# A change to a kernel

A Trainium2 kernel in raw Bass. Each change is traced through the code before it is run; then its result is given, and at the end why.

## The inputs

From the reference program:

~~~python
kernel_name = 'mk_early_fusion_d2_tok_img768_r4_1d703c'
~~~

The reference program's inputs, by name, type and shape:

~~~text
x: float32 [32, 3, 128, 128]
txt: float32 [32, 32, 192]
L0_tok_weight: float32 [192, 3, 16, 16]
L0_tok_move_bias: float32 [3]
L0_attn_Wq: float32 [192, 192]
L0_attn_bq: float32 [192]
L0_attn_Wk: float32 [192, 192]
L0_attn_bk: float32 [192]
L0_attn_Wv: float32 [192, 192]
L0_attn_bv: float32 [192]
L0_attn_Wo: float32 [192, 192]
L0_attn_bo: float32 [192]
L0_ffn_slots: float32 [64, 192]
L0_ffn_scale: float32 [64]
L0_ffn_fc1_weight: float32 [64, 192, 768]
L0_ffn_fc1_bias: float32 [64, 768]
L0_ffn_fc2_weight: float32 [64, 768, 192]
L0_ffn_fc2_bias: float32 [64, 192]
L0_ffn_norm_weight: float32 [192]
L1_attn_Wq: float32 [192, 192]
L1_attn_Wk: float32 [192, 192]
L1_attn_Wv: float32 [192, 192]
L1_ffn_Wr: float32 [192, 8]
L1_ffn_W1: float32 [8, 192, 768]
L1_ffn_b1: float32 [8, 768]
L1_ffn_W2: float32 [8, 768, 192]
L1_ffn_b2: float32 [8, 192]
~~~

## The kernel

This version passes the check below. Parts that the changes do not touch are left out, as marked.

~~~python
from contextlib import ExitStack
import itertools
import numpy as np
import concourse.bass as bass
from concourse import mybir
F32 = mybir.dt.float32
BF16 = mybir.dt.bfloat16
F32R = mybir.dt.float32r
ALU = mybir.AluOpType
ACT = mybir.ActivationFunctionType
AX = mybir.AxisListType
B = 32
T_IMG, T_TXT = 64, 32
T = T_IMG + T_TXT
D = 192
HALF = D // 2
# ... lines 17 to 19 left out
NH, DH = 12, 16
HH = NH // 2
HPAD = 32
HG = 128 // HPAD
NG = NH // HG
TB = T // HPAD
def head_at(r, s):
    return HH * (s // 2) + 2 * r + s % 2
# ... lines 28 to 50 left out
UNROLL = 4
def item(eng, sem, b, per=1):
    eng.wait_ge(sem, b * per + per)
def reused(eng, sem, b, depth, per=1):
    if not isinstance(b, int) or b >= depth:
        eng.wait_ge(sem, b * per - (depth - 1) * per)
def steps(eng, n, stages, unroll=UNROLL, depth=UNROLL):
    last = max(lag for _, lag in stages)
    first = -(-(last + depth) // unroll) * unroll
    for t in range(first):
        for stage, lag in stages:
            if t >= lag:
                stage(t - lag, (t - lag) % unroll)
    end = n // unroll
    with eng.Fori(first // unroll, end) as j:
        for u in range(unroll):
            for stage, lag in stages:
                stage(j * unroll + (u - lag), (u - lag) % unroll)
    for t in range(end * unroll, n + last):
        for stage, lag in stages:
            if t - lag < n:
                stage(t - lag, (t - lag) % unroll)
def few_steps(n, stages, unroll=2):
    for t in range(n + max(lag for _, lag in stages)):
        for stage, lag in stages:
            if 0 <= t - lag < n:
                stage(t - lag, (t - lag) % unroll)
# ... lines 78 to 89 left out
def build(nc, A):
    with ExitStack() as ctx:
        g = Prog(nc)
        def sem(name):
            return ctx.enter_context(nc.semaphore(name))
# ... lines 95 to 100 left out
        g.s_const = sem("s_const")
        g.stats = sb("stats", [T, B, 6])
        g.rstd = sb("rstd", [T, B])
        g.nmr = sb("nmr", [T, B])
# ... lines 105 to 112 left out
        g.s_e, g.s_hi, g.s_lo, g.s_top, g.s_b1r = (sem(n) for n in ("s_e", "s_hi", "s_lo", "s_top", "s_b1r"))
        g.s_x = [sem(f"s_x{i}") for i in range(NX)]
        g.s_add = sem("s_add")
        g.s_ring = [sem(f"s_ring{i}") for i in range(NU)]
        psum = ctx.enter_context(nc.psum_tensor("psum", [128, 8, 512], F32))
        g.ps = psum
        with ExitStack() as lists:
            def small(name, shape):
                return lists.enter_context(nc.sbuf_tensor(name, shape, F32))
            with ExitStack() as layer0:
# ... lines 123 to 126 left out
                g.slT = small0("slT", [HALF, 2, NS])
                with ExitStack() as weights:
                    def weight(name, shape):
                        return weights.enter_context(nc.sbuf_tensor("a_" + name, shape, F32))
                    g.a0 = dict(wqk=weight("wqk", [HALF + 1, 2, 2 * D]), wv=weight("wv", [HALF + 1, 2, D]),
                                wo=weight("wo", [128, 2, D]), bo=weight("bo", [T, D]), hmask=weight("hmask", [HALF, 2]),
# ... lines 133 to 149 left out
def layernorm_scale(eng_v, eng_s, g, s):
    st = g.stats
    mean, half_diff, var, sq = (g.lnt[:, i, :] for i in range(4))
    if eng_v is not None:
        v = eng_v
        v.tensor_tensor(mean, st[:, :, 1], st[:, :, 4], ALU.add).then_inc(s, 1)
        v.tensor_tensor(half_diff, st[:, :, 1], st[:, :, 4], ALU.subtract).then_inc(s, 1)
# ... lines 157 to 163 left out
        v.reciprocal(g.rstd[:, :], sq).then_inc(s, 1)
        v.wait_ge(s, 8)
        v.scalar_tensor_tensor(g.nmr[:, :], mean, -0.5, g.rstd[:, :], ALU.mult, ALU.mult).then_inc(s, 1)
# ... lines 167 to 170 left out
def expert_weights(nc, g, held):
# ... lines 172 to 175 left out
    full = {n: g.flat[:, at:at + size[n]] for n, at in zip(names, itertools.accumulate(size.values(), initial=0))}
# ... lines 177 to 193 left out
def load_attention0(sp, A, g):
    w = g.a0
    sp.dma_start(w["sl"][:, :], A["slots"]).then_inc(g.s_slw, 16)
    sp.dma_start(w["sl_scale"][:, :], A["slot_scale"].unsqueeze(1)).then_inc(g.s_slw, 16)
    sp.dma_start(g.nw[:, :], A["norm_w"].unsqueeze(0).broadcast_to([T, D])).then_inc(g.s_slw, 16)
    sp.dma_start(w["wqk"][0:HALF, :, :], A["a0_wqk"][0:D, :].rearrange("(k p) n -> p k n", k=2)).then_inc(g.s_w0, 16)
    sp.dma_start(w["wqk"][HALF:HALF + 1, 1, :], A["a0_wqk"][D:D + 1, :]).then_inc(g.s_w0, 16)
    sp.dma_start(w["wv"][0:HALF, :, :], A["a0_wv"][0:D, :].rearrange("(k p) n -> p k n", k=2)).then_inc(g.s_w0, 16)
    sp.dma_start(w["wv"][HALF:HALF + 1, 1, :], A["a0_wv"][D:D + 1, :]).then_inc(g.s_w0, 16)
    sp.dma_start(w["wo"][:, :, :], A["a0_wo"].rearrange("(c p) n -> p c n", c=2)).then_inc(g.s_w0, 16)
    sp.dma_start(w["bo"][:, :], A["a0_bo"].unsqueeze(0).broadcast_to([T, D])).then_inc(g.s_w0, 16)
    sp.dma_start(w["hmask"][:, :], A["head_mask"]).then_inc(g.s_w0, 16)
def embed(nc, A, g):
# ... lines 207 to 212 left out
    with ExitStack() as ctx:
        def sem(name):
            return g.phase_sem(name)
# ... lines 216 to 225 left out
        s_w, s_txt = sem("e_w"), sem("e_txt")
        s_x = [sem(f"e_x{c}") for c in range(NCH)]
        s_ones, s_wsign, s_wabs, s_sfps, s_sf = (sem(n) for n in ("e_ones", "e_wsign", "e_wabs", "e_sfps", "e_sf"))
        s_sign, s_row, s_edge, s_tile, s_out, s_stats, s_ln = (
            sem(n) for n in ("e_sign", "e_row", "e_edge", "e_tile", "e_out", "e_stats", "e_ln"))
# ... lines 231 to 246 left out
        def _(pool):
            pool.memset(ones[:, :], 1.0 / KP).then_inc(s_ones, 1)
            pool.wait_ge(s_w, 48)
            for c in range(NCH):
# ... lines 251 to 255 left out
                pool.tensor_tensor(tok, tok, keep[:, :].unsqueeze(2).broadcast_to([128, KC, CH // 8]),
# ... lines 257 to 270 left out
        def _(pe):
# ... lines 272 to 277 left out
            with pe.Fori(0, NCH) as c:
                item(pe, s_edge, c)
                for u in range(TPC):
                    pe.wait_ge(s_out, c * (2 * TPC) + 2 * (u + 1))
                    for k in range(KC):
                        mm = pe.matmul(g.ps[:, u, 0:D], x_sign[:, k, bass.ds(c * CH + u * 128, 128)],
# ... lines 284 to 286 left out
        def _(v):
# ... lines 288 to 291 left out
            def scale_tiles(c):
                for u in range(TPC):
                    v.wait_ge(s_tile, c * TPC + u + 1)
                    for i in range(2):
                        b = c * (2 * TPC) + 2 * u + i
                        v.tensor_tensor(g.h[0:T_IMG, bass.ds(b, 1), :],
                                        g.ps[64 * i:64 * i + 64, u, 0:D].unsqueeze(1),
                                        sf[64 * i:64 * i + 64, :].unsqueeze(1), ALU.mult).then_inc(s_out, 1)
            v.wait_ge(s_txt, 16)
            with v.Fori(0, NCH) as c:
                scale_tiles(c)
                v.wait_ge(s_out, c * SPC + (SPC + 2 * TPC))
                for i in range(SPC):
                    v.bn_stats(g.stats[:, bass.ds(c * SPC + i, 1), :].rearrange("p a s -> p (a s)"),
                               g.h[:, bass.ds(c * SPC + i, 1), :].rearrange("p a d -> p (a d)")).then_inc(s_stats, 1)
            v.wait_ge(s_stats, B)
            layernorm_scale(v, None, g, s_ln)
def attention0(nc, A, g):
    with ExitStack() as ctx:
        def sem(name):
            return g.phase_sem("a_" + name)
        def sb(name, shape, dt=F32):
            return ctx.enter_context(nc.sbuf_tensor("a_" + name, shape, dt))
        wqk, wv, wo, bo, hmask, sl, sl_scale = (
            g.a0[n] for n in ("wqk", "wv", "wo", "bo", "hmask", "sl", "sl_scale"))
        xn = sb("xn", [T, 2, D])
        xT = sb("xT", [HALF + 1, 2, 2, T])
        qT = sb("qT", [HALF, 2, 2, T])
        kT = sb("kT", [HALF, 2, 2, 2, T])
        vv = sb("vv", [T, 4, NH, HPAD])
        p = sb("p", [T, 2, NH, T])
        pT = sb("pT", [T, NG, HG, T])
        oT = sb("oT", [128, 2, T])
        turned = sb("turned", [128, NG, TB, HPAD])
        recip = sb("recip", [128, NG, TB])
        packed = sb("packed", [128, TB, HG, DH])
        sl_junk = sb("sl_junk", [NS, D])
        sl_n = sb("sl_n", [NS, 4])
# ... lines 330 to 344 stand in the diff
        bank_pT = [g.ps[0:T, 6 + r % 2, 0:HG * T] for r in range(NG)]
        block = ctx.enter_context(nc.Block())
        @block.sync
        def _(sp):
            for u in range(NU):
                load_unit(sp, A, g, u)
        @block.gpsimd
        def _(pool):
            pool.memset(vv[:, :, :, :], 1.0).then_inc(s_vset, 1)
# ... lines 354 to 364 stand in the diff
            act.activation(sl_junk[:, :], sl[:, :], ACT.Square, accum_out=sl_n[:, 0:1]).then_inc(s_sl, 1)
            act.wait_ge(s_sl, 1)
            act.activation(sl_n[:, 1:2], sl_n[:, 0:1], ACT.Sqrt).then_inc(s_slroot, 1)
            act.wait_ge(s_vset, 1)
            act.wait_ge(s_w, 7 * 16)
            def x_copy(b, i):
                item(act, s_xTp, b)
# ... lines 372 to 384 stand in the diff
                act.activation(vv[:, i, :, 0:DH],
                               bank_x[0:T, 2 * T:2 * T + D].rearrange("p (h d) -> p h d", d=DH), ACT.Copy).then_inc(s_vs, 1)
# ... lines 387 to 411 stand in the diff
                hb = g.h[:, bass.ds(b, 1), :]
                v.tensor_tensor(hb, bank_out.unsqueeze(1), hb, ALU.add).then_inc(s_res, 1)
                v.wait_ge(s_res, b + 1)
                v.bn_stats(g.stats[:, bass.ds(b, 1), :].rearrange("p a s -> p (a s)"),
                           hb.rearrange("p a d -> p (a d)")).then_inc(s_st, 1)
            def maximum(b, i):
                item(v, s_sc, b)
                v.tensor_reduce(mx[:, i % 2, :].rearrange("p (r h) -> p r h", r=NG), scores, AX.X, ALU.max).then_inc(s_mx, 1)
            def subtract(b, i):
                item(v, s_mx, b)
                reused(v, s_pTp, b, 2, NG)
                v.tensor_tensor(p[:, i % 2, :, :].rearrange("p (r h) t -> p r h t", r=NG), scores,
                                mx[:, i % 2, :].rearrange("p (r h) -> p r h", r=NG).unsqueeze(3).broadcast_to([T, NG, HG, T]),
                                ALU.subtract).then_inc(s_sub, 1)
            def divide(b, i):
                item(v, s_oTp, b)
                reused(v, s_op, b, 1)
                v.transpose(turned[:, :, :, :].rearrange("p r n lane -> p (r n lane)"),
                            bank_oT.rearrange("p r t -> p (r t)")).then_inc(s_sum, 1)
                v.wait_ge(s_sum, 3 * b + 1)
                v.reciprocal(recip[:, :, :], turned[:, :, :, DH]).then_inc(s_sum, 1)
                v.wait_ge(s_sum, 3 * b + 2)
                v.tensor_tensor(packed[:, :, 0:NG, :], turned[:, :, :, 0:DH].rearrange("p r n d -> p n r d"),
                                recip[:, :, :].rearrange("p r n -> p n r").unsqueeze(3).broadcast_to([128, TB, NG, DH]),
                                ALU.mult).then_inc(s_sum, 1)
                v.wait_ge(s_sum, 3 * b + 3)
                v.transpose(oT[:, :, :].rearrange("p c (n lane) -> p n c lane", lane=HPAD),
                            packed[:, :, :, :].rearrange("p n (c r) d -> p n c (r d)", c=2)).then_inc(s_oTs, 1)
            v.memset(packed[:, :, NG, :], 0.0)
            v.wait_ge(s_slroot, 1)
            v.tensor_scalar(sl_n[:, 2:3], sl_n[:, 1:2], EPS, None, ALU.max).then_inc(s_sl, 1)
            v.wait_ge(s_sl, 2)
            v.reciprocal(sl_n[:, 3:4], sl_n[:, 2:3]).then_inc(s_sl, 1)
            v.wait_ge(s_sl, 3)
# ... lines 446 to 452 stand in the diff
        def _(pe):
            pe.wait_ge(g.s_const, 16)
            pe.wait_ge(s_sl, 4)
            for k in range(2):
                mm = pe.transpose(slT_ps[:, k, :], sl[:, k * HALF:(k + 1) * HALF], g.ident[0:NS, 0:NS])
            mm.then_inc(s_slT, 1)
            pe.wait_ge(s_w, 7 * 16)
            pe.wait_ge(s_set, 1)
# ... lines 461 to 485 stand in the diff
                        rows = slice(HPAD * r, HPAD * r + HPAD)
                        mm = pe.matmul(g.ps[0:T, 3 + r, 2 * hf * T:2 * (hf + 1) * T], qT[rows, i % 2, hf, :],
                                       kT[rows, i % 2, hf, :, :].rearrange("p a t -> p (a t)"), start=True, stop=True,
                                       tile_position=(HPAD * r, 0))
                mm.then_inc(s_sc, 1)
            def turn(b, i, r):
# ... lines 492 to 523 stand in the diff
            return ctx.enter_context(nc.sbuf_tensor("m_" + name, shape, dt))
        g.yT = sb("yT", [128, KQ, SH, B])
        g.combT = sb("combT", [128, B, T])
        dispatch(nc, A, g)
        g.y2 = sb("y2", [128, B, D])
        slot_ffn(nc, A, g)
        combine(nc, A, g)
def dispatch(nc, A, g):
    NP = B // 2
    CH = 4
    NQ = B // CH
    with ExitStack() as ctx:
        def sem(name):
            return g.phase_sem("d_" + name)
        def sb(name, shape, dt=F32):
            return ctx.enter_context(nc.sbuf_tensor("d_" + name, shape, dt))
        u = sb("u", [T, B, D])
        junk = sb("junk", [T, D])
        xT = sb("xT", [HALF, 2, 2, 2, T])
        lg = sb("lg", [T, B, NS])
        dm = sb("dm", [NS, 2, CH, T])
        dT = sb("dT", [T, 2, CH, NS])
        cs = sb("cs", [T, 2, 3, CH])
        dsm = sb("dsm", [NS, 2, 3, CH])
        neg_mean = sb("neg_mean", [T, B])
        in_scale = sb("in_scale", [T, B])
        lg_scale = sb("lg_scale", [T, B])
        ss = sb("ss", [T, B])
        root = sb("root", [T, 2, B])
        t_ms = sb("t_ms", [T, B])
        (s_neg, s_u, s_sq, s_xTp, s_xTs, s_raw, s_ms, s_root, s_chain, s_scales, s_lg, s_lgT, s_cmx, s_csub, s_cexp,
         s_csum, s_crs, s_c, s_dmx, s_dsub, s_dexp, s_dsum, s_drs, s_d, s_dTp, s_cTp, s_dTs, s_cTs, s_yp, s_ys) = (
             sem(n) for n in ("neg", "u", "sq", "xTp", "xTs", "raw", "ms", "root", "chain", "scales", "lg", "lgT",
                              "cmx", "csub", "cexp", "csum", "crs", "c", "dmx", "dsub", "dexp", "dsum", "drs", "d",
                              "dTp", "cTp", "dTs", "cTs", "yp", "ys"))
        b_x = [g.ps[0:HALF, i, 0:4 * T].rearrange("p (b k t) -> p b k t", b=2, k=2) for i in range(2)]
        raw = g.ps[0:T, 4:8, :].rearrange("p n (b s) -> p (n b) s", s=NS)
        b_lgT = g.ps[0:NS, 0, 0:CH * T].rearrange("p (b t) -> p b t", b=CH)
# ... lines 562 to 565 left out
        def wide(small, n):
            return small.unsqueeze(2).broadcast_to([small.shape[0], small.shape[1], n])
# ... lines 568 to 570 left out
        def _(v):
            v.tensor_scalar(neg_mean[:, :], g.lnt[:, 0, :], -0.5, None, ALU.mult).then_inc(s_neg, 1)
            v.tensor_tensor(t_ms[:, :], g.rstd[:, :], g.rstd[:, :], ALU.mult).then_inc(s_chain, 1)
# ... lines 574 to 576 left out
            with v.Fori(0, B // UNROLL) as j:
                for i in range(UNROLL):
                    b = j * UNROLL + i
                    v.scalar_tensor_tensor(u[:, bass.ds(b, 1), :], g.h[:, bass.ds(b, 1), :], neg_mean[:, bass.ds(b, 1)],
                                           g.nw[:, :].unsqueeze(1), ALU.add, ALU.mult).then_inc(s_u, 1)
# ... lines 582 to 584 left out
            v.tensor_tensor(in_scale[:, :], in_scale[:, :], g.rstd[:, :], ALU.mult).then_inc(s_chain, 1)
# ... lines 586 to 602 left out
            def dispatch_max(q, i):
# ... lines 604 to 607 left out
                v.tensor_tensor(dm[:, i, :, :], b_lgT, wide(dsm[:, i, 0, :], T), ALU.subtract).then_inc(s_dsub, 1)
# ... lines 609 to 624 left out
            few_steps(NQ, [(dispatch_max, 1), (logits, 0), (scale_turned, 2), (dispatch_sum, 1), (combine_sum, 1)])
        @block.gpsimd
        def _(pool):
            def combine_sub(q, i):
                item(pool, s_cmx, q)
                item(pool, s_lgT, q)
                pool.tensor_tensor(lg[:, chunk(q), :], lg[:, chunk(q), :], wide(cs[:, i, 0, :], NS),
                                   ALU.subtract).then_inc(s_csub, 1)
# ... lines 633 to 639 left out
            few_steps(NQ, [(combine_sub, 0), (scale_d, 1), (scale_c, 1)])
        @block.scalar
        def _(act):
            act.wait_ge(s_ms, 1)
            act.activation(root[:, 0, :], t_ms[:, :], ACT.Sqrt).then_inc(s_root, 1)
            def x_copy(q, i):
                item(act, s_xTp, q)
                reused(act, s_raw, q, 2)
                act.activation(xT[:, i % 2, :, :, :], b_x[i % 2], ACT.Copy).then_inc(s_xTs, 1)
            def square(q, i):
                for b in range(2):
                    act.wait_ge(s_u, q * 2 + b + 1)
                    reused(act, s_sq, q, 1, 2)
                    act.activation(junk[:, :].unsqueeze(1), u[:, bass.ds(q * 2 + b, 1), :], ACT.Square,
                                   accum_out=ss[:, bass.ds(q * 2 + b, 1)]).then_inc(s_sq, 1)
                    act.wait_ge(s_sq, q * 2 + b + 1)
            steps(act, NP, [(x_copy, 1), (square, 0)])
# ... lines 657 to 663 left out
            def turned_copy(q, i):
                item(act, s_cTp, q)
                act.activation(g.combT[:, chunk(q), :], b_cT, ACT.Copy).then_inc(s_cTs, 1)
            def y_copy(q, i):
                item(act, s_yp, q)
                act.activation(g.yT[:, :, :, chunk(q)].rearrange("p k s b -> p b k s"), b_y,
                               ACT.Copy).then_inc(s_ys, 1)
            few_steps(NQ, [(dispatch_exp, 1), (combine_exp, 1), (turned_copy, 2), (y_copy, 3)])
        @block.tensor
        def _(pe):
            def transpose_x(q, i):
                item(pe, s_u, q, 2)
                reused(pe, s_xTs, q, 2)
                for b in range(2):
                    for k in range(2):
                        mm = pe.transpose(b_x[i % 2][:, b, k, :], u[:, q * 2 + b, k * HALF:(k + 1) * HALF],
                                          g.ident[0:T, 0:T])
                mm.then_inc(s_xTp, 1)
            def products(q, i):
                item(pe, s_xTs, q)
                for b in range(2):
                    for k in range(2):
                        mm = pe.matmul(raw[:, q * 2 + b, :], xT[:, i % 2, b, k, :], g.slT[:, k, :], start=(k == 0), stop=(k == 1))
# ... lines 687 to 694 left out
            def transpose_weights(q, i):
# ... lines 696 to 702 left out
                for b in range(CH):
                    for r in range(2):
                        mm = pe.matmul(b_cT[64 * r:64 * r + 64, b, :], lg[:, q * CH + b, :], g.ident[0:T, 0:T],
                                       start=True, stop=True, tile_position=(0, 64 * r))
                mm.then_inc(s_cTp, 1)
            def gather(q, i):
                item(pe, s_dTs, q)
                reused(pe, s_ys, q, 1)
                for b in range(CH):
                    for k in range(KQ):
                        for r in range(2):
                            mm = pe.matmul(b_y[64 * r:64 * r + 64, b, k, :], u[:, q * CH + b, 64 * k:64 * k + 64],
                                           dT[:, i, b, SH * r:SH * (r + 1)], start=True, stop=True,
                                           tile_position=(0, 64 * r))
                mm.then_inc(s_yp, 1)
            few_steps(NP, [(transpose_x, 0), (products, 1)])
            few_steps(NQ, [(transpose_logits, 0), (transpose_weights, 2), (gather, 3)])
def slot_ffn(nc, A, g):
    with ExitStack() as ctx:
        def sem(name):
            return g.phase_sem("f_" + name)
# ... lines 724 to 731 left out
        s_b1, s_b2, s_h1, s_hid_a, s_hid_v, s_hTp, s_hb, s_gelu, s_y2p, s_y2s = (
            sem(n) for n in ("b1", "b2", "h1", "hid_a", "hid_v", "hTp", "hb", "gelu", "y2p", "y2s"))
        s_y2 = [sem(f"y2_{i}") for i in range(2)]
# ... lines 735 to 739 left out
        def _(sp):
            sp.dma_start(b1[:, :, :, :], A["slot_b1"].rearrange("p (g k c) -> p g k c", g=NGR, k=NCK)).then_inc(s_b1, 16)
            for u in range(NU, NGR * PER):
# ... lines 743 to 748 left out
                if u == NU:
                    sp.dma_start(g.y2[NS:2 * NS, :, :], A["fc2_b"].unsqueeze(1).broadcast_to([NS, B, D])).then_inc(s_b2, 16)
            sp.wait_ge(s_b2, 16)
        @block.scalar
        def _(act):
            def evacuate(gr):
                for n in range(2):
# ... lines 756 to 758 left out
                    act.activation(hid[:, 0, n * N2:(n + 1) * N2], b_h[n][0], ACT.Copy).then_inc(s_hid_a, 1)
# ... lines 760 to 778 left out
        def _(v):
# ... lines 780 to 785 left out
            def add_bias(gr):
                for q in range(3):
# ... lines 788 to 790 left out
                    v.tensor_tensor(hT[:, gr % 2, 4 * q:4 * q + 4, :].rearrange("p k (c b) -> p k c b", c=SC),
                                    b_hT[q].rearrange("p (k c b) -> p k c b", k=4, c=SC),
                                    b1[:, gr, 4 * q:4 * q + 4, :].unsqueeze(3).broadcast_to([128, 4, SC, B]),
# ... lines 794 to 801 left out
            for gr in range(NGR):
                add_bias(gr)
# ... lines 804 to 807 left out
        def _(pe):
            def landed(u):
                pe.wait_ge(g.s_ring[u % NU], 16 * (u // NU + 1))
            def first(gr):
# ... lines 812 to 817 left out
                for n in range(2):
                    for k in range(KQ):
                        for c in range(SC):
                            for r in range(2):
                                rows = slice(64 * r, 64 * r + 64)
                                mm = pe.matmul(b_h[n][r][B * c:B * (c + 1), :], g.yT[rows, k, SC * gr + c, :],
                                               w1[c // 2][rows, c % 2, k, n * N2:(n + 1) * N2],
                                               start=(k == 0), stop=(k == KQ - 1), tile_position=(64 * r, B * c))
                    mm.then_inc(s_h1, 1)
            def turn(gr):
                pe.wait_ge(s_hid_a, 2 * gr + 2)
                pe.wait_ge(s_hid_v, 2 * gr + 2)
                for q in range(3):
                    if gr >= 1:
                        pe.wait_ge(s_hb, 3 * (gr - 1) + q + 1)
                    for m in range(4):
                        r, k = (4 * q + m) // FC, (4 * q + m) % FC
                        mm = pe.transpose(b_hT[q][:, 128 * m:128 * (m + 1)], hid[:, r, 128 * k:128 * (k + 1)], g.ident[:, :])
                    mm.then_inc(s_hTp, 1)
            def second(gr):
                for r in range(2):
# ... lines 839 to 843 left out
                    for k in range(FC):
                        for c in range(SC):
                            mm = pe.matmul(b_y[r][B * c:B * (c + 1), :], hT[:, gr % 2, FC * r + k, B * c:B * (c + 1)],
                                           w2[:, c, k, :], start=(k == 0), stop=(k == FC - 1), tile_position=(0, B * c))
                    mm.then_inc(s_y2p, 1)
            first(0)
            for gr in range(NGR):
                turn(gr)
# ... lines 852 to 854 left out
def combine(nc, A, g):
    NB = 8
    with ExitStack() as ctx:
        def sem(name):
            return g.phase_sem("c_" + name)
        s_mm, s_res, s_st, s_ln = (sem(n) for n in ("mm", "res", "st", "ln"))
        block = ctx.enter_context(nc.Block())
        @block.tensor
        def _(pe):
            for b in range(B):
                if b >= NB:
                    pe.wait_ge(s_res, b - NB + 1)
                pe.matmul(g.ps[0:T, b % NB, 0:D], g.combT[:, b, :], g.y2[:, b, :], start=True, stop=True).then_inc(s_mm, 1)
        @block.vector
        def _(v):
            for b in range(B + 1):
                if b < B:
                    v.wait_ge(s_mm, b + 1)
                    v.tensor_tensor(g.h[:, b, :], g.ps[0:T, b % NB, 0:D], g.h[:, b, :], ALU.add).then_inc(s_res, 1)
                if b >= 1:
                    v.wait_ge(s_res, b)
# ... lines 876 to 881 left out
def attention1(nc, A, g):
    with ExitStack() as ctx:
        def sem(name):
            return g.phase_sem("b_" + name)
        def sb(name, shape, dt=F32):
            return ctx.enter_context(nc.sbuf_tensor("b_" + name, shape, dt))
        wqkv = sb("wqkv", [HALF, 2, 3 * D])
# ... lines 889 to 892 left out
        xn = sb("xn", [T, 2, D])
        xT = sb("xT", [HALF, 2, 2, T])
        vv = sb("vv", [T, 4, D])
        ra = sb("ra", [T, 2, 2 * D])
        rb = sb("rb", [T, 2, 2 * D])
        qkT = sb("qkT", [HALF, 2, 4, T])
        p = sb("p", [T, 2, T])
        pT = sb("pT", [T, 2, T])
        sc = sb("sc", [T, 4, 4])
        hn = sb("hn", [T, 4, D])
        hT = sb("hT", [HALF, 2, 2, T])
        wr = sb("wr", [HALF, 2, NE])
        ones = sb("ones", [HALF, T])
        s_keep, s_hTp, s_hTs, s_gp, s_gs, s_ones, s_cs = (
            sem(n) for n in ("keep", "hTp", "hTs", "gp", "gs", "ones", "cs"))
        (s_w, s_xn, s_xTp, s_xTs, s_qk, s_v, s_vs, s_ra, s_rot, s_rTp, s_rTs, s_sc, s_msk, s_mx, s_nm, s_exp, s_rs,
         s_pTp, s_pTs, s_o, s_res, s_st, s_ln) = (sem(n) for n in (
             "w", "xn", "xTp", "xTs", "qk", "v", "vs", "ra", "rot", "rTp", "rTs", "sc", "msk", "mx", "nm", "exp", "rs",
             "pTp", "pTs", "o", "res", "st", "ln"))
        b_x = g.ps[0:HALF, 0, 0:2 * T].rearrange("p (k t) -> p k t", k=2)
        b_qk = g.ps[0:T, 1, 0:2 * D]
        b_v = g.ps[0:T, 2, 0:D]
        b_rT = g.ps[0:HALF, 3, 0:4 * T].rearrange("p (m t) -> p m t", m=4)
# ... lines 916 to 918 left out
        b_hT = g.ps[0:HALF, 7, 0:2 * T].rearrange("p (k t) -> p k t", k=2)
# ... lines 920 to 938 left out
        def _(v):
            v.wait_ge(s_w, 6 * 16)
            def norm_input(b, i):
                reused(v, s_xTp, b, 2)
                v.tensor_scalar(xn[:, i % 2, :].unsqueeze(1), g.h[:, bass.ds(b, 1), :], g.rstd[:, bass.ds(b, 1)],
                                g.nmr[:, bass.ds(b, 1)], ALU.mult, ALU.add).then_inc(s_xn, 1)
# ... lines 945 to 953 left out
            def soften(b, i):
                k = i % 2
                item(v, s_sc, b)
                reused(v, s_pTp, b, 2)
# ... lines 958 to 965 left out
            def residual(b, i):
# ... lines 967 to 970 left out
                v.scalar_tensor_tensor(hn[:, i, :].unsqueeze(1), b_o.unsqueeze(1), sc[:, i, 3:4], g.h[:, bass.ds(b, 1), :],
                                       ALU.mult, ALU.add).then_inc(s_res, 1)
            def statistics(b, i):
                item(v, s_res, b)
                v.bn_stats(g.stats[:, bass.ds(b, 1), :].rearrange("p a s -> p (a s)"), hn[:, i, :]).then_inc(s_st, 1)
            def gate_copy(b, i):
                item(v, s_gp, b)
                v.tensor_copy(g.lg[:, bass.ds(b, 1), :], b_g.unsqueeze(1)).then_inc(s_gs, 1)
            v.wait_ge(s_cs, 1)
            v.tensor_copy(g.colsum[:, :], b_cs).then_inc(s_cs, 1)
            steps(v, B, [(residual, 5), (norm_input, 0), (gate_copy, 7), (statistics, 5), (inverse, 4), (rotate, 2),
# ... lines 982 to 985 left out
        def _(pool):
            pool.memset(ones[:, :], 1.0).then_inc(s_ones, 1)
            def keep(b, i):
                item(pool, s_res, b)
                pool.tensor_copy(g.h[:, bass.ds(b, 1), :], hn[:, i, :].unsqueeze(1)).then_inc(s_keep, 1)
# ... lines 991 to 994 left out
            def split_low(b, i):
                n = b - SPLIT_AT
                if 0 <= n < len(g.pieces):
                    _, full, hi, lo = g.pieces[n]
                    pool.wait_ge(g.s_hi, n + 1)
                    pool.tensor_tensor(lo, full, hi.bitcast(F32), ALU.subtract).then_inc(g.s_lo, 1)
            few_steps(B, [(keep, 5), (add_parts, 2), (split_low, 1)], UNROLL)
        @block.scalar
        def _(act):
            def x_copy(b, i):
                item(act, s_xTp, b)
                reused(act, s_v, b, 2)
                act.activation(xT[:, i % 2, :, :], b_x, ACT.Copy).then_inc(s_xTs, 1)
            def r_copy(b, i):
                item(act, s_rTp, b)
                reused(act, s_sc, b, 2)
                act.activation(qkT[:, i % 2, :, :], b_rT, ACT.Copy).then_inc(s_rTs, 1)
            def p_copy(b, i):
                item(act, s_pTp, b)
                reused(act, s_o, b, 2)
                act.activation(pT[:, i % 2, :], b_pT, ACT.Copy).then_inc(s_pTs, 1)
            def v_copy(b, i):
                item(act, s_v, b)
                reused(act, s_o, b, 4)
                act.activation(vv[:, i, :], b_v, ACT.Copy).then_inc(s_vs, 1)
            def exponent(b, i):
                item(act, s_nm, b)
                reused(act, s_res, b, 4)
                act.activation(p[:, i % 2, :], p[:, i % 2, :], ACT.Exp, scale=SCALE, bias=sc[:, i, 1:2],
                               accum_out=sc[:, i, 2:3]).then_inc(s_exp, 1)
            def h_copy(b, i):
                item(act, s_hTp, b)
                reused(act, s_gp, b, 2)
                act.activation(hT[:, i % 2, :, :], b_hT, ACT.Copy).then_inc(s_hTs, 1)
            def split_high(b, i):
# ... lines 1030 to 1032 left out
                if 0 <= n < len(g.pieces):
                    _, full, hi, _ = g.pieces[n]
                    act.activation(hi, full, ACT.Copy).then_inc(g.s_hi, 1)
            def tail_top(b, i):
                n = b - SPLIT_AT
                if 0 <= n < len(g.pieces) and g.pieces[n][0]:
                    _, _, hi, lo = g.pieces[n]
                    act.wait_ge(g.s_lo, n + 1)
                    act.activation(lo[0:64], hi[0:64].bitcast(F32), ACT.Copy).then_inc(g.s_top, 1)
            few_steps(B, [(x_copy, 1), (r_copy, 3), (p_copy, 4), (h_copy, 6), (v_copy, 2), (exponent, 3), (split_high, 0),
                          (tail_top, 3)],
                      UNROLL)
            layernorm_scale(None, act, g, s_ln)
        @block.tensor
        def _(pe):
# ... lines 1048 to 1052 left out
            def transpose_x(b, i):
                item(pe, s_xn, b)
                reused(pe, s_xTs, b, 1)
                for k in range(2):
                    mm = pe.transpose(b_x[:, k, :], xn[:, i % 2, k * HALF:(k + 1) * HALF], g.ident[0:T, 0:T])
                mm.then_inc(s_xTp, 1)
            def transpose_qk(b, i):
                item(pe, s_rot, b)
                reused(pe, s_rTs, b, 1)
                for m in range(4):
                    mm = pe.transpose(b_rT[:, m, :], ra[:, i % 2, m * HALF:(m + 1) * HALF], g.ident[0:T, 0:T])
                mm.then_inc(s_rTp, 1)
            def transpose_p(b, i):
                item(pe, s_exp, b)
                reused(pe, s_pTs, b, 1)
                pe.transpose(b_pT, p[:, i % 2, :], g.ident[0:T, 0:T]).then_inc(s_pTp, 1)
            def project(b, i):
                item(pe, s_xTs, b)
                reused(pe, s_ra, b, 1)
                for k in range(2):
                    mm = pe.matmul(b_qk, xT[:, i % 2, k, :], wqkv[:, k, 0:2 * D], start=(k == 0), stop=(k == 1))
                mm.then_inc(s_qk, 1)
            def project_v(b, i):
                reused(pe, s_vs, b, 1)
                for k in range(2):
                    mm = pe.matmul(b_v, xT[:, i % 2, k, :], wqkv[:, k, 2 * D:3 * D], start=(k == 0), stop=(k == 1))
                mm.then_inc(s_v, 1)
            def score(b, i):
# ... lines 1081 to 1084 left out
                mm.then_inc(s_sc, 1)
            def attend(b, i):
                item(pe, s_pTs, b)
                item(pe, s_vs, b)
                reused(pe, s_res, b, 1)
                pe.matmul(b_o, pT[:, i % 2, :], vv[:, i, :], start=True, stop=True).then_inc(s_o, 1)
            def turn_h(b, i):
                item(pe, s_res, b)
                reused(pe, s_hTs, b, 1)
                reused(pe, s_gs, b, 1)
                for k in range(2):
                    mm = pe.transpose(b_hT[:, k, :], hn[:, i, k * HALF:(k + 1) * HALF], g.ident[0:T, 0:T])
# ... lines 1097 to 1103 left out
            steps(pe, B, [(gate, 7), (transpose_x, 1), (project, 2), (transpose_qk, 3), (transpose_p, 4), (turn_h, 6),
                          (project_v, 2), (score, 3), (attend, 4)])
def route(nc, A, g):
    with ExitStack() as ctx:
        def sem(name):
            return g.phase_sem("r1_" + name)
        def sb(name, shape, dt=F32):
            return ctx.enter_context(nc.sbuf_tensor("r1_" + name, shape, dt))
        iota, padrow, before, tokid = g.iota, g.padrow, g.before, g.tokid
# ... lines 1113 to 1115 left out
        both = sb("both", [T, B, NE])
# ... lines 1117 to 1132 left out
        s_b1, s_b1h, s_b1l = sem("b1"), sem("b1h"), sem("b1l")
# ... lines 1134 to 1141 left out
        s_h, s_zero, s_norm, s_tab = (sem(n) for n in ("h", "zero", "norm", "tab"))
        s_ones, s_v, s_d, s_ex, s_both, s_pre, s_occ, s_info, s_ohp, s_part, s_chi, s_clo, s_list = (
            sem(n) for n in ("ones", "v", "d", "ex", "both", "pre", "occ", "info", "ohp", "part", "chi", "clo", "list"))
# ... lines 1145 to 1165 left out
        def _(pool):
# ... lines 1167 to 1169 left out
            pool.tensor_tensor(b1_lo[:, :], b1s[:, :], b1_hi[:, :].bitcast(F32), ALU.subtract).then_inc(s_b1l, 1)
# ... lines 1171 to 1177 left out
            for q in range(NP):
# ... lines 1179 to 1181 left out
                pool.tensor_tensor(info[:, q % 2, :, 1, :], occ, tokid[:, cols].unsqueeze(2).broadcast_to([T, PART, NTILES]),
                                   ALU.mult).then_inc(s_info, 1)
                pool.tensor_tensor(info[:, q % 2, :, 3, :], occ, c_lo[:, q // half, cols].bitcast(F32).unsqueeze(
                    2).broadcast_to([T, PART, NTILES]), ALU.mult).then_inc(s_info, 1)
        @block.scalar
        def _(act):
# ... lines 1188 to 1190 left out
            act.activation(b1_hi[:, :], b1s[:, :], ACT.Copy).then_inc(s_b1h, 1)
            act.wait_ge(s_h, 16)
            with act.Fori(0, B // UNROLL) as j:
                for i in range(UNROLL):
                    hb = g.h[:, bass.ds(j * UNROLL + i, 1), :]
                    act.activation(hb, hb, ACT.Identity, scale=g.rstd[:, bass.ds(j * UNROLL + i, 1)],
                                   bias=g.nmr[:, bass.ds(j * UNROLL + i, 1)]).then_inc(s_norm, 1)
            act.wait_ge(s_tab, 10 * 16)
            for _, full, hi, _ in g.late_pieces:
                act.activation(hi, full, ACT.Copy).then_inc(g.s_hi, 1)
        @block.vector
        def _(v):
            done = [0]
            def link(ins):
                done[0] += 1
                ins.then_inc(s_v, 1)
                v.wait_ge(s_v, done[0])
            def wide(x, n):
                return x.unsqueeze(2).broadcast_to([x.shape[0], x.shape[1], n])
            v.wait_ge(g.s_rw, 64)
            v.wait_ge(s_ones, 1)
            link(v.tensor_tensor(g.lg[:, :, :], g.lg[:, :, :], wide(g.rstd[:, :], NE), ALU.mult))
            link(v.tensor_tensor(key[:, :, :], wide(g.nmr[:, :], NE),
                                 g.colsum[:, :].unsqueeze(1).broadcast_to([T, B, NE]), ALU.mult))
            link(v.tensor_tensor(g.lg[:, :, :], g.lg[:, :, :], key[:, :, :], ALU.add))
            experts = iota[0:T, 0:NE].unsqueeze(1).broadcast_to([T, B, NE])
# ... lines 1217 to 1225 left out
            v.tensor_tensor(ex[:, :], m[:, 1, :], m[:, 0, :], ALU.subtract).then_inc(s_d, 1)
# ... lines 1227 to 1240 left out
            link(v.tensor_tensor(n_, upto_, start, ALU.subtract))
# ... lines 1242 to 1245 left out
            link(v.tensor_tensor(shift, ctiles, tiles, ALU.subtract))
            link(v.scalar_tensor_tensor(shift, shift, 128.0, start, ALU.mult, ALU.subtract))
            link(v.tensor_tensor(pos[:, :, :], cum[:, :, :], cnt[:, :, :], ALU.subtract))
# ... lines 1249 to 1260 left out
            v.tensor_tensor(c_lo[:, :, :], c[:, :, :], c_hi[:, :, :].bitcast(F32), ALU.subtract).then_inc(s_clo, 1)
            for q in range(NP):
# ... lines 1263 to 1265 left out
                v.tensor_tensor(info[:, q % 2, :, 0, :], iota[0:T, 0:NTILES].unsqueeze(1).broadcast_to([T, PART, NTILES]),
                                wide(flat(tile)[:, cols], NTILES), ALU.is_equal).then_inc(s_occ, 1)
                v.tensor_tensor(ohp[:, q % 2, :, :], iota[0:T, :].unsqueeze(1).broadcast_to([T, PART, 128]),
# ... lines 1269 to 1272 left out
            link(v.tensor_tensor(tge[:, :, :], wide(iota[0:T, 0:NTILES], NE),
                                 ctiles.unsqueeze(1).broadcast_to([T, NTILES, NE]), ALU.is_ge))
# ... lines 1275 to 1295 left out
def expert_tiles(nc, A, g):
    with ExitStack() as ctx:
        def sem(name):
            return g.phase_sem("x_" + name)
# ... lines 1300 to 1311 left out
        (s_b2, s_mem, s_one, s_lo_v, s_sum, s_xTp, s_xh, s_xl, s_h1, s_r0, s_r1, s_hTp, s_hh, s_hl, s_y, s_ya, s_ys) = (
            sem(n) for n in ("b2", "mem", "one", "lo_v", "sum", "xTp", "xh", "xl", "h1", "r0", "r1", "hTp", "hh", "hl", "y", "ya",
# ... lines 1314 to 1324 left out
        def _(sp):
            sp.dma_start(b2[:, :, :], A["moe_b2"].unsqueeze(0).broadcast_to([128, NE, D])).then_inc(s_b2, 16)
        @block.gpsimd
        def _(pool):
# ... lines 1329 to 1332 left out
            for t in range(NTILES + 4):
                if t < NTILES:
                    if t >= NX:
                        pool.wait_ge(s_xTp, t - NX + 1)
                    pool.indirect_dma_start(out=xg[:, t % NX, :], out_offset=None, in_=A["xtab"][:, :],
                                            in_offset=bass.IndirectOffsetOnAxis(ap=g.idx[:, t:t + 1], axis=0)
                                            ).then_inc(s_x[t % NX], 16)
                if t == NX - 1:
                    for n in on_pool:
                        pool.wait_ge(g.s_hi, n_early + n + 1)
                        _, full, hi, lo = g.late_pieces[n]
                        pool.tensor_tensor(lo, full, hi.bitcast(F32), ALU.subtract).then_inc(g.s_lo, 1)
# ... lines 1345 to 1354 left out
        def _(act):
            def x_copy(i, u):
                item(act, s_xTp, i)
                reused(act, s_h1, i, 1, 2)
                act.activation(x_hi[:, :, :], b_x, ACT.Copy).then_inc(s_xh, 1)
# ... lines 1360 to 1363 left out
            def turn_copy(i, u):
                reused(act, s_y, i, 1)
                for n in range(2):
                    act.wait_ge(s_hTp, i * 2 + n + 1)
                    act.activation(h_hi[:, 3 * n:3 * n + 3, :], b_hT[n], ACT.Copy).then_inc(s_hh, 1)
            def weigh(i, u):
                item(act, s_ya, i)
                act.activation(ys[:, u % 2, :], ys[:, u % 2, :], ACT.Copy,
                               scale=g.cw[:, bass.ds(i, 1)]).then_inc(s_ys, 1)
            steps(act, NTILES, [(relu, 1), (x_copy, 0), (turn_copy, 1), (weigh, 2)])
        @block.vector
        def _(v):
            for n in on_vector:
                v.wait_ge(g.s_hi, n_early + n + 1)
                _, full, hi, lo = g.late_pieces[n]
                v.tensor_tensor(lo, full, hi.bitcast(F32), ALU.subtract).then_inc(s_lo_v, 1)
            v.wait_ge(s_b2, 16)
            def x_rest(i, u):
                item(v, s_xh, i)
                v.tensor_tensor(x_lo[:, 0, :], b_x[:, 0, :], x_hi[:, 0, :].bitcast(F32), ALU.subtract)
                v.tensor_tensor(x_lo[0:64, 1, :], b_x[0:64, 1, :], x_hi[0:64, 1, :].bitcast(F32),
                                ALU.subtract).then_inc(s_xl, 1)
# ... lines 1386 to 1389 left out
            def turn_rest(i, u):
                for n in range(2):
                    v.wait_ge(s_hh, i * 2 + n + 1)
                    v.tensor_tensor(h_lo[:, 3 * n:3 * n + 3, :], b_hT[n], h_hi[:, 3 * n:3 * n + 3, :].bitcast(F32),
                                    ALU.subtract).then_inc(s_hl, 1)
            def add_bias(i, u):
# ... lines 1396 to 1405 left out
        def _(pe):
# ... lines 1407 to 1416 left out
            def transpose_x(i, u):
# ... lines 1418 to 1424 left out
                mm.then_inc(s_xTp, 1)
# ... lines 1426 to 1435 left out
            def turn(i, u):
                item(pe, s_r0, i)
                item(pe, s_r1, i)
                reused(pe, s_hl, i, 1, 2)
                for n in range(2):
                    for k in range(3):
                        c = 3 * n + k
                        mm = pe.transpose(b_hT[n][:, k, :], hid[:, c * 128:(c + 1) * 128], g.ident[:, :])
                    mm.then_inc(s_hTp, 1)
# ... lines 1445 to 1525 left out
~~~

## The check

Each version is built for the chip and then run in the instruction-level simulator with its race detector on. The run must end, and the outputs must be finite and agree with the reference within bounds. A version can fail by a data race, a semaphore race, a deadlock, NaN or inf, wrong values, a read of memory that it has not written, or a refusal by the build. The simulator fills memory that was never written with NaN and refuses most reads of bytes that still belong to an earlier tile.

## Change 1, to the kernel above

~~~diff
--- before.py
+++ after.py
@@ -330,15 +330,16 @@
         mx = sb("mx", [T, 2, NH])
         s_w, s_slw = g.s_w0, g.s_slw
         s_set, s_vset = sem("set"), sem("vset")
-        s_xn, s_bo, s_xTp, s_xTs, s_qkp, s_vp, s_qks, s_vs = (
-            sem(n) for n in ("xn", "bo", "xTp", "xTs", "qkp", "vp", "qks", "vs"))
+        s_xn, s_bo, s_xTp, s_xTs, s_qp, s_kp, s_vp, s_qs, s_ks, s_vs = (
+            sem(n) for n in ("xn", "bo", "xTp", "xTs", "qp", "kp", "vp", "qs", "ks", "vs"))
         s_sc, s_mx, s_sub, s_exp, s_sum = (sem(n) for n in ("sc", "mx", "sub", "exp", "sum"))
         s_pTp, s_pTs, s_oTp, s_oTs, s_op, s_res, s_st, s_ln = (
             sem(n) for n in ("pTp", "pTs", "oTp", "oTs", "op", "res", "st", "ln"))
         s_sl, s_slroot, s_slT = (sem(n) for n in ("sl", "slroot", "slT"))
         slT_ps = g.ps[0:HALF, 7, 0:2 * NS].rearrange("p (k s) -> p k s", k=2)
         bank_x = g.ps[:, 0, :]
-        bank_qk = g.ps[0:HALF, 1, 0:4 * T].rearrange("p (m t) -> p m t", t=T)
+        bank_q = g.ps[0:HALF, 1, 0:2 * T].rearrange("p (m t) -> p m t", t=T)
+        bank_k = g.ps[0:HALF, 1, 2 * T:4 * T].rearrange("p (m t) -> p m t", t=T)
         bank_oT = g.ps[:, 2, 0:NG * T].rearrange("p (r t) -> p r t", t=T)
         bank_out = g.ps[0:T, 2, NG * T:NG * T + D]
         scores = g.ps[0:T, 3:6, 0:HG * T].rearrange("p r (h t) -> p r h t", t=T)
@@ -354,11 +355,15 @@
             pool.wait_ge(s_vset, 1)
             pool.memset(xT[HALF:HALF + 1, :, 1, :], 1.0).then_inc(s_set, 1)
             pool.wait_ge(s_w, 7 * 16)
+            def norm_input(b, i):
+                reused(pool, s_xTp, b, 2)
+                pool.tensor_scalar(xn[:, i % 2, :].unsqueeze(1), g.h[:, bass.ds(b, 1), :], g.rstd[:, bass.ds(b, 1)],
+                                   g.nmr[:, bass.ds(b, 1)], ALU.mult, ALU.add).then_inc(s_xn, 1)
             def add_bias(b, i):
                 item(pool, s_xn, b)
                 hb = g.h[:, bass.ds(b, 1), :]
                 pool.tensor_tensor(hb, hb, bo[:, :].unsqueeze(1), ALU.add).then_inc(s_bo, 1)
-            steps(pool, B, [(add_bias, 0)])
+            few_steps(B, [(norm_input, 0), (add_bias, 0)], UNROLL)
         @block.scalar
         def _(act):
             act.wait_ge(s_slw, 48)
@@ -372,13 +377,16 @@
                 reused(act, s_vp, b, 2)
                 act.activation(xT[0:HALF, i % 2, :, :],
                                bank_x[0:HALF, 0:2 * T].rearrange("p (k t) -> p k t", k=2), ACT.Copy).then_inc(s_xTs, 1)
-            def qk_copy(b, i):
-                item(act, s_qkp, b)
+            def q_copy(b, i):
+                item(act, s_qp, b)
                 reused(act, s_sc, b, 2)
-                act.activation(qT[:, i % 2, :, :], bank_qk[:, 0:2, :], ACT.Copy)
+                act.activation(qT[:, i % 2, :, :], bank_q[:, :, :], ACT.Copy).then_inc(s_qs, 1)
+            def k_copy(b, i):
+                item(act, s_kp, b)
+                reused(act, s_sc, b, 2)
                 for par in range(2):
-                    ins = act.activation(kT[:, i % 2, :, par, :], bank_qk[:, 2:4, :], ACT.Copy, scale=hmask[:, par:par + 1])
-                ins.then_inc(s_qks, 1)
+                    ins = act.activation(kT[:, i % 2, :, par, :], bank_k[:, :, :], ACT.Copy, scale=hmask[:, par:par + 1])
+                ins.then_inc(s_ks, 1)
             def v_copy(b, i):
                 item(act, s_vp, b)
                 reused(act, s_oTp, b, 4)
@@ -387,25 +395,20 @@
             def exponent(b, i):
                 item(act, s_sub, b)
                 act.activation(p[:, i % 2, :, :], p[:, i % 2, :, :], ACT.Exp, scale=DH ** -0.5).then_inc(s_exp, 1)
-            def p_copy(b, rounds):
-                for r in rounds:
-                    act.wait_ge(s_pTp, b * NG + r + 1)
-                    reused(act, s_oTp, b, 1)
-                    act.activation(pT[:, r, :, :], bank_pT[r].rearrange("p (h t) -> p h t", t=T),
-                                   ACT.Copy).then_inc(s_pTs, 1)
+            def p_copy(b, r):
+                act.wait_ge(s_pTp, b * NG + r + 1)
+                reused(act, s_oTp, b, 1)
+                act.activation(pT[:, r, :, :], bank_pT[r].rearrange("p (h t) -> p h t", t=T), ACT.Copy).then_inc(s_pTs, 1)
             def p_copy_first(b, i):
-                p_copy(b, (0, 1))
+                p_copy(b, 0)
+                p_copy(b, 1)
             def p_copy_last(b, i):
-                p_copy(b, (2,))
-            steps(act, B, [(exponent, 3), (qk_copy, 1), (v_copy, 1), (p_copy_first, 3), (x_copy, 0),
-                           (p_copy_last, 3)])
+                p_copy(b, 2)
+            steps(act, B, [(x_copy, 0), (p_copy_first, 3), (q_copy, 1), (p_copy_last, 3), (k_copy, 1), (v_copy, 1),
+                           (exponent, 2)])
             layernorm_scale(None, act, g, s_ln)
         @block.vector
         def _(v):
-            def norm_input(b, i):
-                reused(v, s_xTp, b, 2)
-                v.tensor_scalar(xn[:, i % 2, :].unsqueeze(1), g.h[:, bass.ds(b, 1), :], g.rstd[:, bass.ds(b, 1)],
-                                g.nmr[:, bass.ds(b, 1)], ALU.mult, ALU.add).then_inc(s_xn, 1)
             def residual(b, i):
                 item(v, s_op, b)
                 item(v, s_bo, b)
@@ -446,7 +449,7 @@
             v.tensor_scalar(sl[:, :], sl[:, :], sl_n[:, 3:4], sl_scale[:, 0:1], ALU.mult, ALU.mult).then_inc(s_sl, 1)
             v.wait_ge(s_slT, 1)
             v.tensor_copy(g.slT[:, :, :], slT_ps).then_inc(s_sl, 1)
-            few_steps(B, [(divide, 4), (residual, 5), (norm_input, 0), (maximum, 2), (subtract, 2)], UNROLL)
+            few_steps(B, [(divide, 4), (maximum, 2), (residual, 4), (subtract, 2)], UNROLL)
             v.wait_ge(s_st, B)
             layernorm_scale(v, None, g, s_ln)
         @block.tensor
@@ -461,25 +464,33 @@
             pe.wait_ge(s_sl, 5)
             def transpose_x(b, i):
                 item(pe, s_xn, b)
-                reused(pe, s_vs, b, 1)
+                reused(pe, s_vs, b, 2)
                 for hf in range(2):
                     mm = pe.transpose(bank_x[0:HALF, hf * T:(hf + 1) * T], xn[:, i % 2, hf * HALF:(hf + 1) * HALF],
                                       g.ident[0:T, 0:T])
                 mm.then_inc(s_xTp, 1)
-            def project(b, i):
+            def project(bank, xk, m):
+                pe.matmul(bank[:, m % 2, :], wqk[0:HALF, 0, m * HALF:(m + 1) * HALF], xT[0:HALF, xk, 0, :],
+                          start=True, stop=False)
+                return pe.matmul(bank[:, m % 2, :], wqk[:, 1, m * HALF:(m + 1) * HALF], xT[:, xk, 1, :],
+                                 start=False, stop=True)
+            def project_q(b, i):
                 item(pe, s_xTs, b)
-                reused(pe, s_qks, b, 1)
+                reused(pe, s_ks, b, 1)
+                for m in range(2):
+                    mm = project(bank_q, i % 2, m)
+                mm.then_inc(s_qp, 1)
+            def project_kv(b, i):
+                item(pe, s_qs, b)
+                for m in range(2, 4):
+                    mm = project(bank_k, i % 2, m)
+                mm.then_inc(s_kp, 1)
+                pe.wait_ge(s_xTs, min(b + 2, B) if isinstance(b, int) else b + 2)
                 k = i % 2
-                for m in range(4):
-                    pe.matmul(bank_qk[:, m, :], wqk[0:HALF, 0, m * HALF:(m + 1) * HALF], xT[0:HALF, k, 0, :],
-                              start=True, stop=False)
-                    mm = pe.matmul(bank_qk[:, m, :], wqk[:, 1, m * HALF:(m + 1) * HALF], xT[:, k, 1, :],
-                                   start=False, stop=True)
-                mm.then_inc(s_qkp, 1)
                 pe.matmul(bank_x[0:T, 2 * T:2 * T + D], xT[0:HALF, k, 0, :], wv[0:HALF, 0, :], start=True, stop=False)
                 pe.matmul(bank_x[0:T, 2 * T:2 * T + D], xT[:, k, 1, :], wv[:, 1, :], start=False, stop=True).then_inc(s_vp, 1)
             def score(b, i):
-                item(pe, s_qks, b)
+                item(pe, s_ks, b)
                 reused(pe, s_sub, b, 1)
                 for hf in range(2):
                     for r in range(NG):
@@ -492,32 +503,32 @@
                 for j in range(HG):
                     mm = pe.transpose(bank_pT[r][:, j * T:(j + 1) * T], p[:, i % 2, r * HG + j, :], g.ident[0:T, 0:T])
                 mm.then_inc(s_pTp, 1)
-            def values(b, i, r):
-                pe.wait_ge(s_pTs, b * NG + r + 1)
-                for j in range(HG):
-                    mm = pe.matmul(bank_oT[HPAD * j:HPAD * (j + 1), r, :], vv[:, i, head_at(r, j), :], pT[:, r, j, :],
-                                   start=True, stop=True, tile_position=(0, HPAD * j))
-                return mm
             def turn_first(b, i):
                 item(pe, s_exp, b)
                 reused(pe, s_pTs, b, 1, NG)
                 turn(b, i, 0)
                 turn(b, i, 1)
-            def attend(b, i):
+            def turn_last(b, i):
+                pe.wait_ge(s_pTs, b * NG + 1)
+                turn(b, i, 2)
+            def values(b, i):
                 item(pe, s_vs, b)
-                reused(pe, s_res, b, 2)
+                item(pe, s_pTs, b, NG)
+                reused(pe, s_res, b, 1)
                 reused(pe, s_oTs, b, 1)
-                values(b, i, 0)
-                turn(b, i, 2)
-                values(b, i, 1)
-                values(b, i, 2).then_inc(s_oTp, 1)
+                for r in range(NG):
+                    for j in range(HG):
+                        mm = pe.matmul(bank_oT[HPAD * j:HPAD * (j + 1), r, :], vv[:, i, head_at(r, j), :], pT[:, r, j, :],
+                                       start=True, stop=True, tile_position=(0, HPAD * j))
+                mm.then_inc(s_oTp, 1)
             def output(b, i):
                 item(pe, s_oTs, b)
                 reused(pe, s_res, b, 1)
                 for c in range(2):
                     mm = pe.matmul(bank_out, oT[:, c, :], wo[:, c, :], start=(c == 0), stop=(c == 1))
                 mm.then_inc(s_op, 1)
-            steps(pe, B, [(project, 1), (turn_first, 3), (score, 2), (transpose_x, 0), (attend, 3), (output, 4)])
+            steps(pe, B, [(values, 4), (score, 2), (transpose_x, 0), (turn_first, 3), (output, 4), (project_q, 1), (turn_last, 3),
+                          (project_kv, 1)])
 def soft_moe(nc, A, g):
     with ExitStack() as ctx:
         def sb(name, shape, dt=F32):
~~~

### Trace

1. The hunks in order.
 - Semaphores: `s_qkp`/`s_qks` are replaced by `s_qp, s_kp, s_qs, s_ks`. `bank_qk` becomes `bank_q` (bank 1, columns 0:192) and `bank_k` (bank 1, columns 192:384).
 - Pool: `norm_input` moves here (h, rstd, nmr to xn, `s_xn`), and the queue is unrolled with `few_steps`.
 - ACT: `qk_copy` is split in two, `p_copy` is rewritten, the order changes, and `exponent` goes from lag 3 to 2.
 - DVE: `norm_input` is gone, and `residual` goes from lag 5 to 4.
 - PE: `transpose_x` waits `s_vs` with depth 2. `project` is split into `project_q` and `project_kv`, with a new `s_xTs` wait. `values` runs whole at lag 4, `turn_last` is separate, and the order changes.

2. Names and counts. Every new semaphore is created in one tuple, and the printed lines leave no use of `s_qkp` or `bank_qk`. The phase now takes 2 + 10 + 5 + 8 + 3 = 28 semaphores through `phase_sem`. Dispatch takes 30 the same way.

3. Is `norm_input` legal and ordered on Pool? All its operands are SBUF F32, so the PSUM ban in the Trainium skill's GPSIMD page is not touched. The two [T,1] scalars share one dtype.
 - Slot reuse: `reused(pool, s_xTp, b, 2)` gives `s_xTp >= b-1`. For b=2 that is 1, so transpose 0 has read slot 0.
 - `add_bias(b)` overwrites h(b) after `item(pool, s_xn, b)`, so the read comes first. Both touch the same partitions.
 - Does the final `layernorm_scale` overwrite rstd/nmr while Pool still reads? `s_st >= 32` follows residual(31), which waits `s_bo >= 32`, which follows `s_xn >= 32`. Closed.

4. Bank 0 holds the x transposes (0:192) and V (192:384). Tick t on PE issues transpose_x(t), later project_kv(t-1).
 - Tick 1: transpose_x(1) has no `s_vs` wait, and no V has been written yet. V(0) waits `s_xTs >= 2`, so x_copy(1) has finished reading.
 - Tick 2: transpose_x(2) waits `s_vs >= 1`, which covers v_copy(0). V(1) then waits `s_xTs >= 3`.
 - Tick 20: transpose_x(20) waits `s_vs >= 19`, v_copy(18). V(19) waits 21, x_copy(20).
 - Tick 32: there is no transpose_x(32), so does anything order V(31) after v_copy(30)? project_kv(31) waits `s_qs >= 32`. q_copy(31) sits in ACT tick 32, behind v_copy(30) of tick 31. The Trainium skill's PSUM page calls the ScalarE queue strict FIFO. turn_first(29) also waits `s_exp >= 30`, and exponent(29) is issued after v_copy(30) in tick 31. V(31)'s own wait is `min(33, 32) = 32`, reachable.
 - In the Fori, t reaches 31, so b is at most 30 and b+2 at most 32. Reachable.

5. xT and bank 1. x_copy(b) waits `s_vp >= b-1`. V(b-2) is the last reader of its slot, and matmuls complete in program order (Trainium skill, TensorE page), so the q and k reads are over too.
 - project_q(b) waits `s_ks >= b`: k_copy(b-1) is out of bank 1, and q_copy(b-1) was already covered by project_kv(b-1)'s wait `s_qs >= b`.
 - project_kv(b) writes `bank_k` after `s_qs >= b+1`, so q_copy(b) does not share the bank with PE. k_copy(b) starts at `s_kp`, and the next bank 1 write is project_q(b+1), waiting `s_ks >= b+1`.
 - Each start/stop pair closes before the next start, so clearing the bank's bits loses no partial sum.
 - score(b) waits `s_ks >= b+1`, and PE has already waited `s_qs >= b+1`. Both copies wait `s_sc >= b-1` before reusing slot b%2, so score(b-2) is finished.

6. Banks 6 and 7. turn_first(b) waits `s_pTs >= 3b`, all copies of b-1. Round 2 returns to bank 6, and turn_last waits `s_pTs >= 3b+1`, p_copy(b,0). p_copy(b,1) may read bank 7 meanwhile, which is another bank. slT_ps in bank 7 was drained under `pe.wait_ge(s_sl, 5)`.

7. pT and p. p_copy(b) waits `s_oTp >= b`, values(b-1), and values(b) waits `s_pTs >= 3b+3`. subtract(b) waits `s_pTp >= 3b-3`; for b=2 that is 3, all turns of item 0 from slot 0. vv slot b%4 waits `s_oTp >= b-3`, values(b-4).

8. Banks 2 to 5. values(b) waits `s_res >= b` and `s_oTs >= b`: residual(b-1) and divide(b-1) are out of bank 2. output(b) waits `s_oTs >= b+1`, and divide(b) has finished with the bank. residual(b) reads at `s_op >= b+1`, and PE comes back only with values(b+1). oT reuse keeps `reused(v, s_op, b, 1)`. score(b) waits `s_sub >= b`, which comes after both DVE readers of b-1.

9. Could the new orders form a cycle? At tick t=10:
 - PE values(6) needs p_copy(6,2), ACT tick 9. score(8) needs k_copy(8), ACT tick 9, and subtract(7), DVE tick 9. transpose_x(10) needs v_copy(8), tick 9. turn_first(7) needs exponent(7) and p_copy(6,2), both ACT tick 9.
 - output(6) needs divide(6), first on DVE tick 10, which needs only values(6) and output(5). project_q(9) needs k_copy(8). turn_last(7) needs p_copy(7,0), ACT's second stage, whose inputs are turn_first(7) and values(6). project_kv(9) needs q_copy(9), whose input project_q(9) is already issued, and x_copy(10), ACT's first stage.
 - ACT: p_copy_last(7) follows turn_last(7), k_copy(9) and v_copy(9) follow project_kv(9), and exponent(8) follows subtract(8). DVE reaches subtract(8) after residual(6), which needs output(6) and Pool's add_bias(6).
 - Pool norm_input(10) needs transpose_x(8). Every edge points to an earlier place, so there is no cycle.

10. Ends. ACT's largest lag is 3, PE's is 4. ACT's first Fori trip starts at tick 8 as PE's does, and both tails finish b=31. Slots `(t - lag) % 4` match between engines because they equal b%4.

11. Weighing. The riskiest access is V(t-1) written into bank 0 next to x_copy(t) and v_copy(t-2). `pe.wait_ge(s_xTs, ...)` and `reused(pe, s_vs, b, 2)` close it, and at the last item `item(pe, s_qs, b)` does. What remains is doubt over the builder's handling of the Pool operand form. The forecast is that the version passes.

Verdict before the run: it passes the check (chance of passing: 90 in 100).

### Result

The version failed with a data race.

~~~text
PsumBankConflict: PSUM bank conflict (core 0): PE WRITE(psum) and the earlier Activation READ(psum) both use PSUM bank 0, partitions 0-31, and nothing orders them: the earlier instruction is Activation instruction #30 and engine PE is only synchronized with Activation instructions through #29.
Prior Instruction I-686 : ACT Activation wait:S[a_xTp]>=1 out=[dt.float32@a_xT_set:[[384, 96], [1, 192]]] in=[dt.float32@psum_set:[[4096, 96], [1, 192]], 0, 1, 0] func=ActivationFunctionType.Copy  update:S[a_xTs]++1
Current Instruction I-1662 :  PE Matmult wait:S[a_xn]>=2 out=[dt.float32@psum_set:[[4096, 96], [1, 96]]] in=[dt.float32@ident_set:[[128, 96], [1, 96]], dt.float32@a_xn_set+192:[[384, 96], [1, 96]]] start_tensor_calc=True stop_tensor_calc=True is_transpose=True tile_size=(128, 128) tile_position=(0, 0) 
~~~

## Trying a fix

The prior access waits `a_xTp >= 1` and updates `a_xTs`: it is x_copy(0), reading bank 0. The current one waits `a_xn >= 2`: it is transpose_x(1), overwriting those columns. Its `reused(pe, s_vs, b, 2)` adds no wait at b=1. For b >= 2, project_kv(b-2) in the preceding PE tick already waits `s_xTs >= b`; at tick 1 no such call has run. Step 4 checked only V there and missed the pending x_copy(0). The new `steps` order set this off: formerly project(0) waited for x_copy(0) before transpose_x(1); now project_q(0) comes after it. The repair must order x_copy(b-1) before transpose_x(b). Guarding the stage itself keeps the new order and covers the fill too. The other printed bank writes have their reader waits.

~~~diff
--- before.py
+++ after.py
@@ -466,4 +466,5 @@
                 item(pe, s_xn, b)
                 reused(pe, s_vs, b, 2)
+                reused(pe, s_xTs, b, 1)
                 for hf in range(2):
                     mm = pe.transpose(bank_x[0:HALF, hf * T:(hf + 1) * T], xn[:, i % 2, hf * HALF:(hf + 1) * HALF],
~~~

transpose_x(1) now waits `s_xTs >= 1`, which x_copy(0) raises after its read of bank 0. Later items wait for a count that project_kv has already required, so no new cycle arises: x_copy(0) needs only transpose_x(0) and is first in ACT's order. The wait adds no semaphore or memory. The remaining risk is a later conflict hidden by this early stop; the recounted orders of banks 1 to 7 and of the tail show none. Chance of passing: 90 in 100.

The patched version passed the check.

The pass confirms that the missing order was between `x_copy(0)` and `transpose_x(1)`; the patched version was not run on a chip. The added wait cures the fault. It gives up only that one overlap, since later items already had the order, and it keeps every part of the change. Placing `project_q` before `transpose_x` in PE's list would supply the order too, but would give up part of the new stage order.

## Why change 1 failed

PE may write a bank and quadrant again only once that write is ordered after every earlier reader there, and on the first trips `reused` emits no wait. Two things protected these lines before the change: `project(0)` came first in PE's tick 1 and waited `s_xTs >= 1`, and `reused(pe, s_vs, b, 1)` gave `s_vs >= 1`, raised by `v_copy(0)` behind `x_copy(0)` on ACT. The old depth cannot simply return: in the new order V(0) is issued after `transpose_x(1)`, so that wait would deadlock.

A chip could be harmed: the same bytes are overwritten under a reader. The Trainium skill's PSUM page also says that a TensorE write and a ScalarE read on one bank and quadrant at once raise `PSUM_COLLISION`, mostly with wrong data for the reader.

The trace in hindsight. Step 4 reached the exact place and wrote "transpose_x(1) has no `s_vs` wait, and no V has been written yet." It asked only about V, the tenant of columns 192:384, and not who still reads columns 0:192, left by `transpose_x(0)`.

Listing bank 0's readers at that moment gives `x_copy(0)`. PE's waits before `transpose_x(1)` are the setup waits, `s_xn >= 1` and `s_xn >= 2`, none of which implies that copy. Pool's `norm_input` waits in its loop only on `s_xTp`, which PE raises, and at b=1 not even on that, so `s_xn` does not bring the order indirectly.

For b=2 and b=20 step 4 again named only `v_copy`. Those trips are safe through the `s_xTs` wait in `project_kv`, which the step credited only to V's write. The `s_vs` wait covers them as well, since ACT issues `x_copy(b-1)` before `v_copy(b-2)` in tick b-1, but the step did not say so. Step 11 repeated the gap by naming V's write as the riskiest access and calling it closed.

To carry over. When a reuse wait on a PSUM bank with several readers is deepened or its stage is moved, list every reader that may still be pending there and find what orders the next write after it, directly or through another wait. Do this for the first trips separately, where `reused` emits nothing and waits from earlier ticks may not yet exist.
